# A change to a kernel

A Trainium2 kernel in raw Bass for eight cores. Each change is traced through the code before it is run; then its result is given, and at the end why.

## The inputs

From the reference program:

~~~python
kernel_name = 'mk_prb_d1_jaxref_1024_3d6b6d'
def setup_inputs(seed: int = 0):
    np.random.seed(seed)
    _w = jnp.asarray
    def _L0_attn_setup():
        import jax, jax.numpy as jnp
        import numpy as np
        D_K = 128
        key = jax.random.key(seed)
        ks = jax.random.split(key, 5)
        B, T, D = (4, 2048, 1024)
        scale = 0.02
        return {'x': jax.random.normal(ks[0], (B, T, D), dtype=jnp.float32), 'Wq': jax.random.normal(ks[1], (D, D_K), dtype=jnp.float32) * scale, 'Wk': jax.random.normal(ks[2], (D, D_K), dtype=jnp.float32) * scale, 'Wv': jax.random.normal(ks[3], (D, D_K), dtype=jnp.float32) * scale, 'Wo': jax.random.normal(ks[4], (D_K, D), dtype=jnp.float32) * scale}
    _L0_attn_in = _L0_attn_setup()
    def _L0_ffn_setup():
        import jax, jax.numpy as jnp
        import numpy as np
        B, S, D_MODEL, D_FF = (4, 2048, 1024, 4096)
        def _quantum_transform(hidden, theta, w_real, w_imag):
            imag = w_imag * jnp.sin(theta + hidden * 0.1)
            quantum_phase = jnp.cos(theta) * w_real + jnp.sin(theta) * w_imag
            return hidden + quantum_phase * imag * 0.1
        key = jax.random.key(seed)
        ks = jax.random.split(key, 8)
        return {'x': jax.random.normal(ks[0], (B, S, D_MODEL), dtype=jnp.float32), 'W1': jax.random.normal(ks[1], (D_MODEL, D_FF), dtype=jnp.float32) * (1.0 / np.sqrt(D_MODEL)), 'b1': jnp.zeros((D_FF,), dtype=jnp.float32), 'quantum_phases': jax.random.normal(ks[2], (D_FF,), dtype=jnp.float32) * (2.0 * np.pi), 'quantum_weights_real': jax.random.normal(ks[3], (D_FF,), dtype=jnp.float32) * 0.1, 'quantum_weights_imag': jax.random.normal(ks[4], (D_FF,), dtype=jnp.float32) * 0.1, 'W2': jax.random.normal(ks[5], (D_FF, D_MODEL), dtype=jnp.float32) * (1.0 / np.sqrt(D_FF)), 'b2': jnp.zeros((D_MODEL,), dtype=jnp.float32)}
    _L0_ffn_in = _L0_ffn_setup()
    _d = {
        "L0_attn_x": _L0_attn_in["x"],
        "L0_attn_Wq": _L0_attn_in["Wq"],
        "L0_attn_Wk": _L0_attn_in["Wk"],
        "L0_attn_Wv": _L0_attn_in["Wv"],
        "L0_attn_Wo": _L0_attn_in["Wo"],
        "L0_ffn_W1": _L0_ffn_in["W1"],
        "L0_ffn_b1": _L0_ffn_in["b1"],
        "L0_ffn_quantum_phases": _L0_ffn_in["quantum_phases"],
        "L0_ffn_quantum_weights_real": _L0_ffn_in["quantum_weights_real"],
        "L0_ffn_quantum_weights_imag": _L0_ffn_in["quantum_weights_imag"],
        "L0_ffn_W2": _L0_ffn_in["W2"],
        "L0_ffn_b2": _L0_ffn_in["b2"],
    }
    _x0 = _d["L0_attn_x"]
    _d["L0_attn_x"] = jax.random.normal(jax.random.fold_in(jax.random.key(seed), 1), (16, 2048, 1024), dtype=_x0.dtype)
    del _x0
    return _d
~~~

## The kernel

This version passes the check below.

~~~python
import math
import numpy as np
import ml_dtypes
from contextlib import ExitStack
import concourse.bass as bass
import concourse.mybir as mybir
from concourse.bass_utils import run_bass_kernel_spmd
F32 = mybir.dt.float32
BF16 = mybir.dt.bfloat16
AF = mybir.ActivationFunctionType
ALU = mybir.AluOpType
AX = mybir.AxisListType
NCORE = 8
T = 2048
D = 1024
DK = 128
DFF = 4096
NSEQ = 2
NTOK = NSEQ * T
NCD = D // 128
NCF = DFF // 128
GT = 256
NG = NTOK // GT
GPS = T // GT
QSCALE = float(DK) ** -0.5
LNEPS = 1e-5
LAG = 5
NRB = 12
PIECES = (2, 2, 2, 2, 4, 4, 4, 4, 4, 4)
NPIECE = len(PIECES)
FIRST = [sum(PIECES[:p]) for p in range(NPIECE)]
PIECE_OF = [p for p in range(NPIECE) for _ in range(PIECES[p])]
MAGIC = 1.5 * 2.0 ** 23
PI_HI = 3.140625
PI_LO = math.pi - PI_HI
class Queue:
    def __init__(self, sem):
        self.sem = sem
        self.count = 0
        self.items = []
        self.passed = {}
    def after(self, *tokens):
        for tok in tokens:
            if tok is None:
                continue
            sem, value = tok
            if self.passed.get(sem.name, 0) >= value:
                continue
            self.passed[sem.name] = value
            self.items.append(lambda e, sem=sem, value=value: e.wait_ge(sem, value))
    def do(self, fn):
        self.items.append(fn)
    def mark(self, fn):
        self.count += 1
        self.items.append(lambda e: fn(e).then_inc(self.sem, 1))
        return (self.sem, self.count)
    def run(self, engine):
        for fn in self.items:
            fn(engine)
class Landing:
    def __init__(self, sem):
        self.sem = sem
        self.n = 0
    def start(self, queue, fn):
        self.n += 16
        queue.do(lambda e: fn(e).then_inc(self.sem, 16))
        return (self.sem, self.n)
def build_nc():
    nc = bass.Bass("TRN2", target_bir_lowering=False)
    def dram(name, shape, dt=F32, kind="ExternalInput"):
        return nc.dram_tensor(name, shape, dt, kind=kind).ap()
    x_in = dram("x", [NTOK, D])
    w1 = dram("w1", [D * DFF])
    w2 = dram("w2", [DFF * D])
    wqkv = dram("wqkv", [128, 3 * NCD * DK])
    wo = dram("wo", [DK, D])
    fpar = dram("fpar", [128, 4 * NCF])
    b2rep = dram("b2rep", [128, D])
    maskd = dram("maskd", [128, 128], BF16)
    idn = dram("idn", [128, 128], BF16)
    fcst = dram("fcst", [128, 8])
    out = dram("out", [NTOK, D], kind="ExternalOutput")
    with ExitStack() as ctx:
        def sbuf(name, shape, dt=F32):
            return ctx.enter_context(nc.sbuf_tensor(name, shape, dt))
        def psum(name, shape, dt=F32):
            return ctx.enter_context(nc.psum_tensor(name, shape, dt))
        def sem(name):
            return ctx.enter_context(nc.semaphore(name))
        W1_sb = sbuf("W1_sb", [128, NCD * DFF], BF16)
        W2_sb = sbuf("W2_sb", [128, NCF * D], BF16)
        Wqkv_sb = sbuf("Wqkv_sb", [128, 3 * NCD * DK], BF16)
        Wq_sb, Wk_sb, Wv_sb = (Wqkv_sb[:, i * NCD * DK:(i + 1) * NCD * DK]
                               for i in range(3))
        Wo_sb = sbuf("Wo_sb", [128, D], BF16)
        fp_sb = sbuf("fp_sb", [128, 4 * NCF])
        Rp_sb = sbuf("Rp_sb", [128, NCF])
        ph_sb = sbuf("ph_sb", [128, NCF])
        idn_sb = sbuf("idn_sb", [128, 128], BF16)
        mask_sb = sbuf("mask_sb", [128, 128], BF16)
        fc_sb = sbuf("fc_sb", [128, 8])
        X = [sbuf(f"X{i}", [128, D]) for i in range(5)]
        xn_tm = sbuf("xn_tm", [128, D], BF16)
        xn = [sbuf(f"xn{i}", [128, NCD * GT], BF16) for i in range(3)]
        Q_fm = sbuf("Q_fm", [128, GT], BF16)
        K_fm = sbuf("K_fm", [128, T], BF16)
        V_tm = sbuf("V_tm", [128, T], BF16)
        lg = sbuf("lg", [128, T])
        pr = sbuf("pr", [128, T], BF16)
        pT = sbuf("pT", [128, T], BF16)
        diag = sbuf("diag", [128, 128], BF16)
        o_fm = [sbuf(f"o_fm{i}", [128, GT], BF16) for i in range(2)]
        rb = [sbuf(f"rb{i}", [128, GT], BF16) for i in range(NRB)]
        ss = [sbuf(f"ss{i}", [128, GT], BF16) for i in range(2)]
        u2 = [sbuf(f"u2{i}", [128, GT]) for i in range(2)]
        bn = [sbuf(f"bn{i}", [128, 12]) for i in range(2)]
        mv = [sbuf(f"mv{i}", [128, 2]) for i in range(2)]
        rs = [sbuf(f"rs{i}", [128, 2]) for i in range(2)]
        mx = sbuf("mx", [128, 8])
        sm = [sbuf(f"sm{i}", [128, 2]) for i in range(2)]
        psO = [psum(f"psO{i}", [128, 512]) for i in range(4)]
        psW = [psum(f"psW{i}", [128, 512]) for i in range(2)]
        psA = [psum(f"psA{i}", [128, 512]) for i in range(2)]
        pe = Queue(sem("s_pe"))
        dve = Queue(sem("s_dve"))
        act = Queue(sem("s_act"))
        pool = Queue(sem("s_pool"))
        sp = Queue(sem("s_sp"))
        land = lambda name: Landing(sem(name))
        l_const = land("l_const")
        l_idn = land("l_idn")
        l_mask = land("l_mask")
        l_b2 = [land(f"l_b2_{i}") for i in range(5)]
        l_fc = land("l_fc")
        l_w1 = [land(f"l_w1_{i}") for i in range(NPIECE)]
        l_w2 = [land(f"l_w2_{i}") for i in range(NPIECE)]
        l_wqkv = land("l_wqkv")
        l_wo = land("l_wo")
        l_x = [land(f"l_x{i}") for i in range(5)]
        l_o = [[land(f"l_o{i}{h}") for h in range(2)] for i in range(5)]
        t_x = {}
        def load_x(tile, buf, *free):
            sp.after(*free)
            t_x[tile] = l_x[buf].start(sp, lambda e: e.dma_start(
                X[buf][:], x_in[tile * 128:(tile + 1) * 128, :]))
        load_x(0, 0)
        load_x(1, 1)
        load_x(2, 2)
        load_x(3, 3)
        t_const = l_const.start(act, lambda e: e.dma_start(fp_sb[:], fpar))
        t_fc = l_fc.start(act, lambda e: e.dma_start(fc_sb[:], fcst))
        t_idn = l_idn.start(act, lambda e: e.dma_start(idn_sb[:], idn))
        t_w1, t_w2 = {}, {}
        def load_w1(p):
            cols = NCD * PIECES[p] * 128
            src = w1[FIRST[p] * 128 * D:FIRST[p] * 128 * D + 128 * cols].rearrange(
                "(p c) -> p c", p=128)
            dst = W1_sb[:, FIRST[p] * D:FIRST[p] * D + cols]
            t_w1[p] = l_w1[p].start(pool, lambda e: e.dma_start(dst, src))
        def load_w2(p):
            cols = PIECES[p] * D
            src = w2[FIRST[p] * 128 * D:FIRST[p] * 128 * D + 128 * cols].rearrange(
                "(p c) -> p c", p=128)
            dst = W2_sb[:, FIRST[p] * D:FIRST[p] * D + cols]
            t_w2[p] = l_w2[p].start(pool, lambda e: e.dma_start(dst, src))
        def w1_block(c, k):
            p = PIECE_OF[c]
            at = FIRST[p] * D + (k * PIECES[p] + c - FIRST[p]) * 128
            return W1_sb[:, at:at + 128]
        load_w1(0)
        load_w2(0)
        load_w1(1)
        load_w2(1)
        b1c = fp_sb[:, 0:NCF]
        thc = fp_sb[:, NCF:2 * NCF]
        wrc = fp_sb[:, 2 * NCF:3 * NCF]
        wic = fp_sb[:, 3 * NCF:4 * NCF]
        tmp = [lg[:, i * NCF:(i + 1) * NCF] for i in range(6)]
        act.do(lambda e: e.preload_act_table_set("trig_and_small"))
        dve.after(t_const)
        k0 = dve.mark(lambda e: e.tensor_scalar(
            tmp[0], thc, 1.0 / math.pi, MAGIC, ALU.mult, ALU.add))
        dve.after(k0)
        k1 = dve.mark(lambda e: e.tensor_scalar(
            tmp[0], tmp[0], MAGIC, None, ALU.subtract))
        dve.after(k1)
        k2 = dve.mark(lambda e: e.scalar_tensor_tensor(
            tmp[1], tmp[0], -PI_HI, thc, ALU.mult, ALU.add))
        dve.after(k2)
        k3 = dve.mark(lambda e: e.scalar_tensor_tensor(
            tmp[1], tmp[0], -PI_LO, tmp[1], ALU.mult, ALU.add))
        act.after(k3, t_fc)
        act.do(lambda e: e.activation(tmp[2], tmp[1], AF.Sin))
        t_sc = act.mark(lambda e: e.activation(
            tmp[3], tmp[1], AF.Sin, bias=fc_sb[:, 0:1]))
        def phases():
            dve.after(t_sc)
            k4 = dve.mark(lambda e: e.tensor_tensor(tmp[4], tmp[3], wrc, ALU.mult))
            k5 = dve.mark(lambda e: e.tensor_tensor(tmp[5], tmp[2], wic, ALU.mult))
            dve.after(k5)
            k6 = dve.mark(lambda e: e.tensor_tensor(tmp[4], tmp[4], tmp[5], ALU.add))
            dve.after(k6)
            t_rp = dve.mark(lambda e: e.scalar_tensor_tensor(
                Rp_sb[:], tmp[4], 0.1, wic, ALU.mult, ALU.mult))
            t_ph = dve.mark(lambda e: e.scalar_tensor_tensor(
                ph_sb[:], b1c, 0.1, tmp[1], ALU.mult, ALU.add))
            return t_rp, t_ph
        bank_no = [0]
        bank_free = [None, None]
        def take_bank():
            b = bank_no[0] % 2
            bank_no[0] += 1
            return b, bank_free[b]
        t_xn = {}
        xn_buf = [g % 3 for g in range(NG)]
        t_tm_free = {}
        f1_done = {}
        ln_ix = [0]
        def ln_stats(tile, buf):
            i = ln_ix[0] % 2
            ln_ix[0] += 1
            dve.after(t_x[tile])
            dve.do(lambda e: e.bn_stats(bn[i][:, 0:6], X[buf][:, 0:512]))
            t = dve.mark(lambda e: e.bn_stats(bn[i][:, 6:12], X[buf][:, 512:1024]))
            dve.after(t)
            t = dve.mark(lambda e: e.bn_aggr(mv[i][:], bn[i][:]))
            pool.after(t)
            t = pool.mark(lambda e: e.tensor_scalar(
                rs[i][:, 0:1], mv[i][:, 1:2], LNEPS, None, ALU.add))
            pool.after(t, t_fc)
            t = pool.mark(lambda e: e.tensor_tensor(
                rs[i][:, 1:2], rs[i][:, 0:1], fc_sb[:, 1:2], ALU.pow))
            return i, t
        def ln_norm(buf, st, tm, tm_key):
            i, t = st
            dve.after(t, t_tm_free.get(tm_key))
            return dve.mark(lambda e: e.tensor_scalar(
                tm, X[buf][:], mv[i][:, 0:1], rs[i][:, 1:2],
                ALU.subtract, ALU.mult))
        def ln_transpose(tile, tm, tm_key, t_norm):
            g, tt = divmod(tile, 2)
            b, free = take_bank()
            ps = psA[b][:].bitcast(BF16)
            pe.after(t_norm, t_idn, free)
            for k in range(NCD):
                fn = lambda e, k=k: e.transpose(
                    ps[:, k * 128:(k + 1) * 128], tm[:, k * 128:(k + 1) * 128],
                    idn_sb[:])
                if k < NCD - 1:
                    pe.do(fn)
            t = pe.mark(fn)
            t_tm_free[tm_key] = t
            dve.after(t, f1_done[g - 3] if g >= 3 else None)
            dst = xn[xn_buf[g]][:].rearrange("p (k n) -> p k n", k=NCD)[
                :, :, tt * 128:(tt + 1) * 128]
            t_xn[g, tt] = bank_free[b] = dve.mark(lambda e: e.tensor_copy(
                dst, ps.rearrange("p (k n) -> p k n", k=NCD)))
        t_q, t_k, t_v = {}, {}, {}
        def qk(g):
            b, free = take_bank()
            xg = xn[xn_buf[g]]
            pe.after(t_xn[g, 0], t_xn[g, 1], t_wqkv, free)
            for col, w in ((0, Wq_sb), (GT, Wk_sb)):
                for k in range(NCD):
                    fn = lambda e, k=k, col=col, w=w: e.matmul(
                        psA[b][:, col:col + GT], w[:, k * DK:(k + 1) * DK],
                        xg[:, k * GT:(k + 1) * GT], start=(k == 0),
                        stop=(k == NCD - 1), skip_group_check=True)
                    if col == 0 or k < NCD - 1:
                        pe.do(fn)
            t = pe.mark(fn)
            pos = (g % GPS) * GT
            act.after(t)
            t_q[g] = act.mark(lambda e: e.activation(
                Q_fm[:], psA[b][:, 0:GT], AF.Copy, scale=QSCALE))
            t_k[g] = bank_free[b] = act.mark(lambda e: e.copy(
                K_fm[:, pos:pos + GT], psA[b][:, GT:2 * GT]))
        def vv(g):
            b, free = take_bank()
            xg = xn[xn_buf[g]]
            pe.after(t_wqkv, free)
            for tt in range(2):
                for k in range(NCD):
                    fn = lambda e, k=k, tt=tt: e.matmul(
                        psA[b][:, tt * 128:(tt + 1) * 128],
                        xg[:, k * GT + tt * 128:k * GT + (tt + 1) * 128],
                        Wv_sb[:, k * DK:(k + 1) * DK], start=(k == 0),
                        stop=(k == NCD - 1), skip_group_check=True)
                    if tt == 0 or k < NCD - 1:
                        pe.do(fn)
            t = pe.mark(fn)
            pos = (g % GPS) * GT
            act.after(t)
            t_v[g] = bank_free[b] = act.mark(lambda e: e.copy(
                V_tm[:, pos:pos + GT], psA[b][:, 0:GT]))
        state = {"exp": None, "pt": None}
        t_max, t_exp, t_diag, t_pt, t_o = {}, {}, {}, {}, {}
        wo_done = {}
        seg_w = lambda J, si: min((J % 16 + 1) * 128 - si * 512, 512)
        n_seg = lambda J: (J % 16) // 4 + 1
        def logits(J, si):
            g, half = divmod(J, 2)
            w = seg_w(J, si)
            last = si == n_seg(J) - 1
            b, free = take_bank()
            pe.after(t_q[g], t_k[g], t_mask, t_idn, free)
            fn = lambda e: e.matmul(
                psA[b][:, 0:w], Q_fm[:, half * 128:(half + 1) * 128],
                K_fm[:, si * 512:si * 512 + w], start=True, stop=not last,
                skip_group_check=True)
            if last:
                pe.do(fn)
                fn = lambda e: e.matmul(
                    psA[b][:, w - 128:w], idn_sb[:], mask_sb[:], start=False,
                    stop=True, skip_group_check=True)
            t = pe.mark(fn)
            dve.after(t, state["exp"])
            t = dve.mark(lambda e: e.tensor_scalar(
                lg[:, si * 512:si * 512 + w], psA[b][:, 0:w], 1.0, None,
                ALU.mult, ALU.max, accum_out=mx[:, si:si + 1]))
            bank_free[b] = t
            if last:
                dve.after(t)
                t_max[J] = dve.mark(lambda e: e.tensor_reduce(
                    mx[:, 4:5], mx[:, 0:si + 1], AX.X, ALU.max, negate=True))
        def expo(J):
            n = (J % 16 + 1) * 128
            act.do(lambda e: e.preload_act_table_set("exp_and_others"))
            act.after(t_max[J], state["pt"])
            state["exp"] = t_exp[J] = act.mark(lambda e: e.activation(
                pr[:, 0:n], lg[:, 0:n], AF.Exp, bias=mx[:, 4:5],
                accum_out=sm[J % 2][:, 0:1]))
            act.do(lambda e: e.preload_act_table_set("trig_and_small"))
            dve.after(t_exp[J])
            t = dve.mark(lambda e: e.reciprocal(sm[J % 2][:, 1:2], sm[J % 2][:, 0:1]))
            dve.after(t, state["pt"])
            t_diag[J] = dve.mark(lambda e: e.tensor_scalar(
                diag[:], idn_sb[:], sm[J % 2][:, 1:2], None, ALU.mult))
        def probs_t(J, si):
            w = seg_w(J, si)
            b, free = take_bank()
            pe.after(t_diag[J], free)
            for c in range(w // 128):
                fn = lambda e, c=c: e.matmul(
                    psA[b][:, c * 128:(c + 1) * 128],
                    pr[:, si * 512 + c * 128:si * 512 + (c + 1) * 128],
                    diag[:], start=True, stop=True, skip_group_check=True)
                if c < w // 128 - 1:
                    pe.do(fn)
            state["pt"] = t = pe.mark(fn)
            act.after(t)
            t_pt[J, si] = bank_free[b] = act.mark(lambda e: e.copy(
                pT[:, si * 512:si * 512 + w], psA[b][:, 0:w]))
        def weighted(J):
            g, half = divmod(J, 2)
            qi = J % 16
            b, free = take_bank()
            pe.after(t_pt[J, n_seg(J) - 1], t_v[g], free)
            for c in range(qi + 1):
                fn = lambda e, c=c: e.matmul(
                    psA[b][:, 0:128], V_tm[:, c * 128:(c + 1) * 128],
                    pT[:, c * 128:(c + 1) * 128], start=(c == 0),
                    stop=(c == qi), skip_group_check=True)
                if c < qi:
                    pe.do(fn)
            t = pe.mark(fn)
            act.after(t, wo_done[g - 2] if g >= 2 else None)
            t_o[J] = bank_free[b] = act.mark(lambda e: e.copy(
                o_fm[g % 2][:, half * 128:(half + 1) * 128], psA[b][:, 0:128]))
        passes = [(0, 0, 6), (1, 0, 10), (0, 6, 18), (1, 10, 24), (0, 18, 32),
                  (1, 24, 32)]
        passes += [(g, 0, NCF) for g in range(2, NG)]
        units = [(g, c, c == a, c == b - 1, b == NCF)
                 for g, a, b in passes for c in range(a, b)]
        NU = len(units)
        t_sin, t_stt, t_relu, t_f2 = {}, {}, {}, {}
        bank_out = [None] * 4
        res = {}
        t_res = {}
        def f1(u):
            g, c = units[u][:2]
            xg = xn[xn_buf[g]]
            pe.after(t_w1[PIECE_OF[c]], t_xn[g, 0], t_xn[g, 1], t_stt.get(u - 2))
            for k in range(NCD):
                fn = lambda e, k=k: e.matmul(
                    psW[u % 2][:, 0:GT],
                    w1_block(c, k),
                    xg[:, k * GT:(k + 1) * GT], start=(k == 0),
                    stop=(k == NCD - 1), skip_group_check=True)
                if k < NCD - 1:
                    pe.do(fn)
            t = pe.mark(fn)
            f1_done[g] = t
            act.after(t, t_ph, t_stt.get(u - 2))
            t_sin[u] = act.mark(lambda e: e.activation(
                ss[u % 2][:], psW[u % 2][:, 0:GT], AF.Sin, scale=0.1,
                bias=ph_sb[:, c:c + 1]))
            if u >= 1:
                relu(u - 1)
            dve.after(t_sin[u], t_rp)
            t_stt[u] = dve.mark(lambda e: e.scalar_tensor_tensor(
                u2[u % 2][:], ss[u % 2][:], Rp_sb[:, c:c + 1],
                psW[u % 2][:, 0:GT], ALU.mult, ALU.add))
        def relu(u):
            c = units[u][1]
            dve.after(t_stt[u], t_f2.get(u - NRB))
            t_relu[u] = dve.mark(lambda e: e.tensor_scalar(
                rb[u % NRB][:], u2[u % 2][:], b1c[:, c:c + 1], 0.0,
                ALU.add, ALU.max))
        def evict(g, i, done, final):
            tt, h = divmod(i, 2)
            xt = X[res[g][tt]]
            dve.after(done, t_res[g][tt] if final else None)
            partial[g, i] = bank_out[i] = dve.mark(lambda e: e.tensor_tensor(
                xt[:, h * 512:(h + 1) * 512], psO[i][:],
                xt[:, h * 512:(h + 1) * 512], ALU.add))
            return bank_out[i]
        def store(g, i, t):
            tt, h = divmod(i, 2)
            buf = res[g][tt]
            tile = 2 * g + tt
            sp.after(t)
            return l_o[buf][h].start(sp, lambda e: e.dma_start(
                out[tile * 128:(tile + 1) * 128, h * 512:(h + 1) * 512],
                X[buf][:, h * 512:(h + 1) * 512]))
        x_free = []
        partial = {}
        def wo_share(g):
            pe.after(t_wo, t_o[2 * g], t_o[2 * g + 1])
            for i in range(4):
                tt, h = divmod(i, 2)
                fn = lambda e, i=i, tt=tt, h=h: e.matmul(
                    psO[i][:], o_fm[g % 2][:, tt * 128:(tt + 1) * 128],
                    Wo_sb[:, h * 512:(h + 1) * 512], start=False,
                    stop=False, skip_group_check=True)
                if i < 3:
                    pe.do(fn)
            wo_done[g] = pe.mark(fn)
        def f2(us):
            g = units[us[0]][0]
            first, last, final = units[us[0]][2], units[us[-1]][3], units[us[-1]][4]
            for u in us:
                pe.after(t_relu[u], t_w2[PIECE_OF[units[u][1]]])
            for i in range(4):
                tt, h = divmod(i, 2)
                if first:
                    pe.after(bank_out[i])
                for u in us:
                    c = units[u][1]
                    fn = lambda e, i=i, tt=tt, h=h, u=u, c=c: e.matmul(
                        psO[i][:], rb[u % NRB][:, tt * 128:(tt + 1) * 128],
                        W2_sb[:, c * D + h * 512:c * D + (h + 1) * 512],
                        start=first and u == us[0], stop=last and u == us[-1],
                        skip_group_check=True)
                    if u == us[-1] and (last or i == 3):
                        done = pe.mark(fn)
                    else:
                        pe.do(fn)
                if last:
                    t = evict(g, i, done, final)
                    if final:
                        t = store(g, i, t)
                        if h == 1:
                            buf = res[g][tt]
                            x_free.append((buf, (
                                (l_o[buf][0].sem, l_o[buf][0].n), t)))
            for u in us:
                t_f2[u] = done
        plan = {}
        def at(slot, fn):
            plan.setdefault(slot, []).append(fn)
        ln_state = {}
        def take_x(tile):
            buf, free = x_free.pop(0)
            load_x(tile, buf, *free)
            return buf
        def plan_ln(g):
            base = 32 * (g - 2)
            a, b = 2 * g, 2 * g + 1
            def load(tile):
                ln_state[tile] = 4 if tile == 4 else take_x(tile)
            def stats(tile):
                ln_state[tile] = (ln_state[tile], ln_stats(tile, ln_state[tile]))
            def norm(tile):
                buf, st = ln_state[tile]
                t = ln_norm(buf, st, xn_tm[:], "tm")
                ln_state[tile] = t
                x_free.append((buf, (t,)))
            def trans(tile):
                ln_transpose(tile, xn_tm[:], "tm", ln_state[tile])
            if a != 4:
                at(base + 6, lambda: load(a))
            else:
                ln_state[a] = 4
            at(base + 12, lambda: stats(a))
            at(base + 13, lambda: norm(a))
            at(base + 15, lambda: load(b))
            wait = 6 if g == 3 else 0
            at(base + 18 + wait, lambda: trans(a))
            at(base + 20, lambda: stats(b))
            at(base + 23 + wait // 2, lambda: norm(b))
            at(base + 26 + wait // 3, lambda: trans(b))
        lag = {}
        def plan_tile(J, l0, e0, t0, p0):
            for si in range(n_seg(J)):
                at(l0 + si, lambda si=si: logits(J, si))
                at(t0 + 2 * (si // 2), lambda si=si: probs_t(J, si))
            at(e0, lambda: expo(J))
            at(p0, lambda: weighted(J))
            lag[e0 + 2] = lag[e0 + 3] = 3
            lag[e0 + 4] = lag[e0 + 5] = 4
        def plan_att(g):
            base = 32 * (g - 1)
            at(base + 3, lambda: qk(g))
            at(base + 4, lambda: vv(g))
            plan_tile(2 * g, base + 5, base + 10, base + 14, base + 18)
            plan_tile(2 * g + 1, base + 17, base + 22, base + 26, base + 30)
        def plan_res(g):
            base = 32 * g
            def load(tt):
                res.setdefault(g, []).append(take_x(2 * g + tt))
            for tt in range(2):
                at(base + 16 + 2 * tt, lambda tt=tt: load(tt))
                at(base + 19 + 2 * tt, lambda tt=tt: add_b2(g, tt, t_x[2 * g + tt]))
            at(base + 14, lambda: wo_share(g))
        def add_b2(g, tt, *ready):
            buf = res[g][tt]
            pool.after(*ready)
            t = l_b2[buf].start(pool, lambda e: e.dma_start(
                X[buf][:], b2rep, accum_op=ALU.add))
            t_res.setdefault(g, []).append(t)
        tms = [(xn_tm[:], "tm"), (pr[:, 0:D], "p0"), (pr[:, D:2 * D], "p1"),
               (lg[:, 1024:1536].bitcast(BF16), "lg")]
        sts, norms = {}, {}
        sts[0] = ln_stats(0, 0)
        t_rp, t_ph = phases()
        sts[1] = ln_stats(1, 1)
        load_w1(2)
        load_w2(2)
        def norm(tile):
            norms[tile] = ln_norm(tile, sts[tile], *tms[tile])
        norm(0)
        norm(1)
        ln_transpose(0, *tms[0], norms[0])
        ln_transpose(1, *tms[1], norms[1])
        sp.after(norms[1])
        load_x(4, 4)
        t_mask = l_mask.start(sp, lambda e: e.dma_start(mask_sb[:], maskd))
        for tile in (2, 3):
            sts[tile] = ln_stats(tile, tile)
        load_w1(3)
        load_w2(3)
        t_wqkv = l_wqkv.start(pool, lambda e: e.dma_start(Wqkv_sb[:], wqkv))
        load_w1(4)
        load_w2(4)
        t_wo = l_wo.start(pool, lambda e: e.dma_start(Wo_sb[:], wo))
        for p in range(5, NPIECE):
            load_w1(p)
            load_w2(p)
        at(0, lambda: norm(2))
        at(1, lambda: norm(3))
        at(2, lambda: ln_transpose(2, *tms[2], norms[2]))
        at(4, lambda: ln_transpose(3, *tms[3], norms[3]))
        def first_attention():
            state["exp"] = t_rp
            dve.after(t_tm_free["lg"], t_ph)
            state["pt"] = t_tm_free["p1"]
            act.after(t_tm_free["p0"])
        res[0], res[1] = [0, 1], [2, 3]
        for tt in range(2):
            at(40, lambda tt=tt: add_b2(0, tt, partial[0, 2 * tt], partial[0, 2 * tt + 1]))
            at(50, lambda tt=tt: add_b2(1, tt, partial[1, 2 * tt], partial[1, 2 * tt + 1]))
        at(30, lambda: wo_share(0))
        at(41, lambda: wo_share(1))
        at(18, lambda: qk(0))
        at(19, lambda: vv(0))
        at(20, first_attention)
        plan_tile(0, 20, 21, 23, 24)
        plan_tile(1, 22, 25, 27, 28)
        at(27, lambda: qk(1))
        at(28, lambda: vv(1))
        plan_tile(2, 29, 30, 32, 33)
        plan_tile(3, 31, 34, 36, 37)
        for g in range(2, NG):
            plan_ln(g)
            plan_att(g)
            plan_res(g)
        pass_end = [u for u in range(NU) if units[u][3]]
        end_of = [min(e for e in pass_end if e >= u) for u in range(NU)]
        nxt = 0
        for slot in range(NU + 4):
            if slot < NU:
                f1(slot)
            elif slot == NU:
                relu(NU - 1)
            for fn in plan.pop(slot, []):
                fn()
            while nxt < NU and slot - nxt >= lag.get(slot, LAG):
                end = end_of[nxt]
                if nxt < end - 2:
                    f2([nxt])
                    nxt += 1
                elif slot >= end + 3:
                    f2(list(range(nxt, end + 1)))
                    nxt = end + 1
                else:
                    break
        assert nxt == NU and not plan
        for buf in range(5):
            for h in range(2):
                if l_o[buf][h].n:
                    sp.after((l_o[buf][h].sem, l_o[buf][h].n))
        with nc.Block() as block:
            @block.sync
            def _(e):
                sp.run(e)
            @block.gpsimd
            def _(e):
                pool.run(e)
            @block.vector
            def _(e):
                dve.run(e)
            @block.scalar
            def _(e):
                act.run(e)
            @block.tensor
            def _(e):
                pe.run(e)
    return nc
def kernel(L0_attn_x, L0_attn_Wq, L0_attn_Wk, L0_attn_Wv, L0_attn_Wo,
           L0_ffn_W1, L0_ffn_b1, L0_ffn_quantum_phases,
           L0_ffn_quantum_weights_real, L0_ffn_quantum_weights_imag,
           L0_ffn_W2, L0_ffn_b2):
    f32 = lambda a: np.ascontiguousarray(np.asarray(a, dtype=np.float32))
    x = f32(L0_attn_x)
    wq, wk, wv, wo = f32(L0_attn_Wq), f32(L0_attn_Wk), f32(L0_attn_Wv), f32(L0_attn_Wo)
    w1, w2 = f32(L0_ffn_W1), f32(L0_ffn_W2)
    b2 = f32(L0_ffn_b2)
    def by_piece(w, axes):
        return np.concatenate([np.ascontiguousarray(
            w(slice(128 * FIRST[p], 128 * (FIRST[p] + PIECES[p]))).transpose(axes)
        ).reshape(-1) for p in range(NPIECE)])
    w1r = by_piece(lambda f: w1[:, f].reshape(NCD, 128, -1), (1, 0, 2))
    w2r = by_piece(lambda f: w2[f].reshape(-1, 128, D), (1, 0, 2))
    rows = lambda w: w.reshape(NCD, 128, DK).transpose(1, 0, 2).reshape(128, NCD * DK)
    wqkv = np.ascontiguousarray(np.concatenate([rows(wq), rows(wk), rows(wv)], axis=1))
    per_feat = lambda a: f32(a).reshape(NCF, 128).T
    fpar = np.ascontiguousarray(np.concatenate(
        [per_feat(L0_ffn_b1), per_feat(L0_ffn_quantum_phases),
         per_feat(L0_ffn_quantum_weights_real),
         per_feat(L0_ffn_quantum_weights_imag)], axis=1))
    b2rep = np.ascontiguousarray(np.broadcast_to(b2.reshape(1, D), (128, D)))
    maskd = np.where(np.triu(np.ones((128, 128), dtype=bool), k=1),
                     np.float32(-1e9), np.float32(0.0)).astype(ml_dtypes.bfloat16)
    idn = np.eye(128, dtype=ml_dtypes.bfloat16)
    fcst = np.zeros((128, 8), dtype=np.float32)
    fcst[:, 0] = math.pi / 2
    fcst[:, 1] = -0.5
    nc = build_nc()
    in_maps = []
    for i in range(NCORE):
        xc = np.ascontiguousarray(x[NSEQ * i:NSEQ * (i + 1)].reshape(NTOK, D))
        in_maps.append({
            "x": xc, "w1": w1r, "w2": w2r, "wqkv": wqkv, "wo": wo,
            "fpar": fpar, "b2rep": b2rep, "maskd": maskd, "idn": idn, "fcst": fcst,
        })
    res = run_bass_kernel_spmd(nc, in_maps, core_ids=list(range(NCORE)))
    outs = [r["out"].reshape(NSEQ, T, D) for r in res.results]
    return np.ascontiguousarray(np.concatenate(outs, axis=0))
~~~

## The check

Each version is built for the chip and then run in the instruction-level simulator with its race detector on. The run must end, and the outputs must be finite and agree with the reference within bounds. A version can fail by a data race, a semaphore race, a deadlock, NaN or inf, wrong values, a read of memory that it has not written, or a refusal by the build. The simulator fills memory that was never written with NaN and refuses most reads of bytes that still belong to an earlier tile.

## Change 1, to the kernel above

~~~diff
--- before.py
+++ after.py
@@ -135,6 +135,8 @@
         l_w1 = [land(f"l_w1_{i}") for i in range(NPIECE)]
         l_w2 = [land(f"l_w2_{i}") for i in range(NPIECE)]
         l_wqkv = land("l_wqkv")
+        l_xt = land("l_xt")
+        l_pt = land("l_pt")
         l_wo = land("l_wo")
         l_x = [land(f"l_x{i}") for i in range(5)]
         l_o = [[land(f"l_o{i}{h}") for h in range(2)] for i in range(5)]
@@ -250,11 +252,18 @@
                     pe.do(fn)
             t = pe.mark(fn)
             t_tm_free[tm_key] = t
-            dve.after(t, f1_done[g - 3] if g >= 3 else None)
+            dve.after(t)
             dst = xn[xn_buf[g]][:].rearrange("p (k n) -> p k n", k=NCD)[
                 :, :, tt * 128:(tt + 1) * 128]
             t_xn[g, tt] = bank_free[b] = dve.mark(lambda e: e.tensor_copy(
                 dst, ps.rearrange("p (k n) -> p k n", k=NCD)))
+        def ln_move(tile, t_norm):
+            g, tt = divmod(tile, 2)
+            dst = xn[xn_buf[g]][:].rearrange("p (k n) -> p k n", k=NCD)[
+                :, :, tt * 128:(tt + 1) * 128]
+            sp.after(t_norm, f1_done[g - 3] if g >= 3 else None)
+            t_xn[g, tt] = t_tm_free["tm"] = l_xt.start(
+                sp, lambda e: e.dma_start_transpose(dst, xn_tm[:]))
         t_q, t_k, t_v = {}, {}, {}
         def qk(g):
             b, free = take_bank()
@@ -293,7 +302,7 @@
             act.after(t)
             t_v[g] = bank_free[b] = act.mark(lambda e: e.copy(
                 V_tm[:, pos:pos + GT], psA[b][:, 0:GT]))
-        state = {"exp": None, "pt": None}
+        state = {"exp": None, "pt": None, "pv": None}
         t_max, t_exp, t_diag, t_pt, t_o = {}, {}, {}, {}, {}
         wo_done = {}
         seg_w = lambda J, si: min((J % 16 + 1) * 128 - si * 512, 512)
@@ -333,9 +342,21 @@
             act.do(lambda e: e.preload_act_table_set("trig_and_small"))
             dve.after(t_exp[J])
             t = dve.mark(lambda e: e.reciprocal(sm[J % 2][:, 1:2], sm[J % 2][:, 0:1]))
+            if J >= 4:
+                dve.after(t)
+                t = dve.mark(lambda e: e.tensor_scalar(
+                    pr[:, 0:n], pr[:, 0:n], sm[J % 2][:, 1:2], None, ALU.mult))
+                probs_move(J, n, t)
+                return
             dve.after(t, state["pt"])
             t_diag[J] = dve.mark(lambda e: e.tensor_scalar(
                 diag[:], idn_sb[:], sm[J % 2][:, 1:2], None, ALU.mult))
+        def probs_move(J, n, t_norm):
+            dst = pT[:, 0:n].rearrange("p (c q) -> p c q", q=128)
+            sp.after(t_norm, state["pv"])
+            state["exp"] = t_norm
+            state["pt"] = t_pt[J, n_seg(J) - 1] = l_pt.start(
+                sp, lambda e: e.dma_start_transpose(dst, pr[:, 0:n]))
         def probs_t(J, si):
             w = seg_w(J, si)
             b, free = take_bank()
@@ -363,7 +384,7 @@
                     stop=(c == qi), skip_group_check=True)
                 if c < qi:
                     pe.do(fn)
-            t = pe.mark(fn)
+            state["pv"] = t = pe.mark(fn)
             act.after(t, wo_done[g - 2] if g >= 2 else None)
             t_o[J] = bank_free[b] = act.mark(lambda e: e.copy(
                 o_fm[g % 2][:, half * 128:(half + 1) * 128], psA[b][:, 0:128]))
@@ -487,7 +508,7 @@
                 ln_state[tile] = t
                 x_free.append((buf, (t,)))
             def trans(tile):
-                ln_transpose(tile, xn_tm[:], "tm", ln_state[tile])
+                ln_move(tile, ln_state[tile])
             if a != 4:
                 at(base + 6, lambda: load(a))
             else:
@@ -511,10 +532,19 @@
             lag[e0 + 4] = lag[e0 + 5] = 4
         def plan_att(g):
             base = 32 * (g - 1)
+            a, b = 2 * g, 2 * g + 1
             at(base + 3, lambda: qk(g))
             at(base + 4, lambda: vv(g))
-            plan_tile(2 * g, base + 5, base + 10, base + 14, base + 18)
-            plan_tile(2 * g + 1, base + 17, base + 22, base + 26, base + 30)
+            for si in range(n_seg(a)):
+                at(base + 5 + si, lambda si=si: logits(a, si))
+                at(base + 18 + (0, 0, 1, 2)[si], lambda si=si: logits(b, si))
+            at(base + 10, lambda: expo(a))
+            at(base + 22, lambda: expo(b))
+            at(base + 26, lambda: weighted(a))
+            at(base + 33, lambda: weighted(b))
+            for s, e, left in ((12, 14, 3), (14, 18, 4), (24, 26, 3), (26, 33, 4)):
+                for slot in range(base + s, base + e):
+                    lag[slot] = left
         def plan_res(g):
             base = 32 * g
             def load(tt):
~~~

### Trace

1. The diff, hunk by hunk.
   - Two new semaphores, `l_xt` and `l_pt`.
   - `ln_transpose` loses the `f1_done[g - 3]` wait. New `ln_move` transposes `xn_tm` into `xn[g % 3]` by an SP DMA and counts on `l_xt`.
   - `state` gains `"pv"`.
   - `expo` for J >= 4 scales `pr` in place on DVE, calls `probs_move` and returns. `probs_move` transposes `pr` into the single `pT` by an SP DMA on `l_pt`.
   - `weighted` stores its PE mark in `state["pv"]`.
   - `plan_ln`'s `trans` uses `ln_move`.
   - `plan_att` drops `plan_tile` and places `logits`, `expo` and `weighted` itself. `probs_t` is no longer planned for J >= 4, and the lag slots change.

2. The dropped wait in `ln_transpose`. It is now called only for tiles 0 to 3, so g is 0 or 1 and the old term was `None`. Nothing is lost. `ln_move` carries the term: `sp.after(t_norm, f1_done[g - 3] if g >= 3 else None)`.

3. Is the token final at that moment? For g=3, base is 32 and `trans(6)` is at 32+18+6 = 56. Group 0's last unit is slot 55 (passes end at 6, 16, 28, 42, 56, 64), so `f1_done[0]` is its last mark. For g=5, `trans(10)` is at slot 114, and group 2 ended at slot 95. `qk(g-3)` and `vv(g-3)`, which also read that xn buffer, come earlier on PE, whose matmuls complete in program order.

4. `xn_tm` reuse and `l_xt`. The transpose reads `xn_tm`, and `t_tm_free["tm"]` becomes its landing token. `norm(b)` at base+23 (base+26 for g=3) comes after `trans(a)` at base+18 (base+24 for g=3), and `ln_norm` does `dve.after(t, t_tm_free.get(tm_key))`. So tile b's norm, and hence its transpose, starts only after tile a's full 16 has arrived. The Trainium skill's DMA page warns that two in-flight DMAs sharing one semaphore can satisfy each other's waits; here they never overlap. Readers `f1` and `qk` wait for both `t_xn` tokens.

5. Operand legality. The transposes are bf16, from SP (hardware descriptor generation), into SBUF, with 128 partitions and column counts in multiples of 128. Shapes: `dst` is [128, 8, 128] from [128, 1024] for xn, and [128, n/128, 128] from [128, n] for pT. The layout wanted is feature (or key) on partitions, block k, token n, the same order the PE path produced. All transposes come from one queue, so the two-stream corruption on the DMA page does not arise. The body of `dma_start_transpose` is not printed; nothing shown refuses it.

6. The new arithmetic in `expo`. Reciprocal is marked and waited, then `pr` is scaled in place by `sm[J % 2][:, 1:2]`. DVE has already waited for `t_exp[J]`, so `pr` and the sum are complete. Then `probs_move` waits `t_norm`. The next `expo` waits `state["pt"]`, the landing of this DMA, before overwriting `pr`. So `pr` is safe, and successive `l_pt` DMAs are also serialised through ACT, DVE and SP.

7. `lg` and `mx`. `state["exp"] = t_norm` is a DVE mark made after DVE waited on `t_exp[J]`, so the next tile's `logits` write to `lg` follows the exp's read. The call order holds: `expo(a)` at base+10, first `logits(b)` at base+18, `expo(b)` at base+22, next group's logits at base+37. The last `logits(b)` is at base+20, before `expo(b)`.

8. `pT`: who writes it and who reads it. The writer is the DMA in `probs_move`, after `sp.after(t_norm, state["pv"])`. The reader is `weighted(J)` on PE, `pT[:, c * 128:(c + 1) * 128]`, after `t_pt[J, n_seg(J) - 1]`. `state["pv"]` is set only when `weighted` is emitted, so the guard protects whichever `weighted` was emitted last before `probs_move`.

9. Run for g=2, base 32, a=4, b=5.
   - Slot 37: `weighted(3)` sets `pv` to its PE mark.
   - Slot 42: `expo(4)` calls `probs_move(4)`, which waits `pv` = weighted(3), writes `pT[:, 0:640]` and raises `l_pt` to 16.
   - Slot 50 on: `logits(5)`.
   - Slot 54: `expo(5)` calls `probs_move(5)`. `state["pv"]` is still weighted(3), because `weighted(a)` is planned `at(base + 26, ...)` = slot 58. SP's table has already passed that value, so no new PE wait is even emitted.
   - Slot 58: `weighted(4)` is emitted and reads `pT[:, 0:640]`.
   - Slot 65: `weighted(5)`.

10. Does another line put the tile-5 DMA after the tile-4 read? Its `t_norm` depends on `t_exp[5]`, which depends on `t_max[5]` (logits(5) on PE, slot 50 or 51, before `weighted(4)` in PE order) and on `l_pt` reaching 16. None depends on `weighted(4)`. In the other direction, `weighted(4)` waits `l_pt` >= 16, `t_v[2]` and its bank. The bank token comes from an earlier `take_bank` user and never from SP's second transpose landing. Thus the DMA writing tile 5's probabilities over `pT[:, 0:768]` and the PE read for tile 4 are unordered.

11. Timing. The DMA is issued once exp and scaling of tile 5 finish, a few slots after 54, and a DMA carries about 2 µs of fixed cost; PE reaches `weighted(4)` four slots later. The two can overlap, or the write can come wholly first, giving tile 4 the rows of tile 5. The single `pT` has no second slot. The same happens for every g from 2 to 15; for the middle g=8, base 224, `expo(17)` is at 246 and `weighted(16)` at 250.

12. The b to next a handover: `weighted(b)` at base+33, next `probs_move(a)` at base+42. There `pv` is right, so only the a to b step is open.

13. Remaining places. `V_tm`: `weighted(b)` at base+33 precedes `vv(g+1)` at base+36 on PE, and ACT writes after that mark. `wo_share(g)` at base+46 follows both `weighted` calls; g=15 gives 481 against 494. Every wait names a token already emitted, so no cycle of waits forms. SBUF does not grow.

14. Weighing. The missing order on `pT` is structural and holds on every pass from g=2. With the race detector on it should be reported before any comparison of values; wrong values are the consequence if it were not. The forecast is a data race between `probs_move(b)`'s DMA write of `pT` and `weighted(a)`'s read.

Verdict before the run: it fails with a data race (chance of passing: 4 in 100).

### Result

The version failed with a data race.

~~~text
RaceCondition: Single-core race (core 0)
READ(pT) without proper synchronization with prior op WRITE(pT) that updates l_pt to 32, but this READ only waited on l_pt >= 16. The prior op is SDMA packets on HWDGE queue of SP (qSPDynamicHW) engines 0,1,2,3,4,5,6,7,8,9,10,11,12,13,14,15 (#12 on engine 0).
Prior Instruction I-65 :  SP DmaTransposeAnt out=[dt.bfloat16@pT_set:[[2048, 128], [128, 6], [1, 128]]] in=[dt.bfloat16@pr_set:[[2048, 128], [1, 768]]] tile_src_rows=16 tile_src_cols=128  update:S[l_pt]+=16
Current Instruction I-6406 :  PE Matmult out=[dt.float32@psA0_set:[[512, 128], [1, 128]]] in=[dt.bfloat16@pT_set:[[2048, 128], [1, 128]], dt.bfloat16@V_tm_set:[[2048, 128], [1, 128]]] start_tensor_calc=True stop_tensor_calc=False tile_size=(128, 128) tile_position=(0, 0) 
~~~

## Trying a fix

Steps 9 and 10 found this fault. The message's WRITE raising l_pt to 32, 768 columns wide, is probs_move(5); the Matmult waiting only for 16 is weighted(4). Planning weighted(a) before expo(b) makes state["pv"] name it, whereas a second pT would cost 4 KiB per partition.

~~~diff
--- before.py
+++ after.py
@@ -541,5 +541,5 @@
             at(base + 10, lambda: expo(a))
             at(base + 22, lambda: expo(b))
-            at(base + 26, lambda: weighted(a))
+            at(base + 21, lambda: weighted(a))
             at(base + 33, lambda: weighted(b))
             for s, e, left in ((12, 14, 3), (14, 18, 4), (24, 26, 3), (26, 33, 4)):
~~~

With weighted(a) at base+21, probs_move(b) at base+22 waits on SP for its PE mark, so the second transpose follows the reads of pT; the b to next a step was already right. The last logits(b) is at base+20. Each psum bank still carries its release, and every wait names an earlier token, so no cycle forms. What remains is a fault the first one hid, for instance in the xn transposes or numerical bounds. Chance of passing: 88 in 100.

The patched version passed the check.

The run confirms that one moved line orders the read of `weighted(a)` before the second transpose; the patched version was not run on a chip. The patch cures the fault and adds the order that the single `pT` needs. It gives up slots in which the first transpose could land, 11 after `expo(a)` where there were 16. Issuing `probs_move(b)` later, after `weighted(a)` at `base + 26`, is another place to mend.

## Why change 1 failed

A guard taken from `state["pv"]` covers only a `weighted` already emitted when SP's wait is built; that rule comes from the code's waits. In the passing kernel `probs_t(5)` followed `weighted(4)` on PE, and the ACT copy into `pT` waited for the mark of `probs_t`. The overview page of the Trainium skill says engines run independently and unsynchronised access to one memory is a real hazard, so a chip can give tile 4 the probabilities of tile 5 (not run).

The trace in hindsight. The forecast was right, by the true cause. Steps 9 and 10 decided it.

One detail of step 10 is false: it says "slot 50 or 51"; with offsets `(0, 0, 1, 2)` and two segments, both calls of `logits(5)` fall at slot 50. The finding does not rest on it.

Step 5 left the unprinted body of `dma_start_transpose` open; the message shows that the build accepted it. The pass of the patched version bears out the `xn_tm` and `lg` steps for the simulator only. The timing in step 11 was not measured.

To carry over. When the write of a reused buffer is guarded by a token looked up at emission time, check that the last reader of the old contents is emitted before that wait is built, or that another chain of waits orders the write after the read.
